# A change to a kernel

A Trainium2 kernel in raw Bass. Each change is traced through the code before it is run; then its result is given, and at the end why.

## The inputs

From the reference program:

~~~python
kernel_name = 'mk_gnn_ffn_d1_gnn_r8_162dd4'
~~~

The reference program's inputs, by name, type and shape:

~~~text
x: float32 [1250, 768]
src: int32 [21250]
dst: int32 [21250]
L0_gnn_W1: float32 [768, 2048]
L0_gnn_att_src1: float32 [4, 512]
L0_gnn_att_dst1: float32 [4, 512]
L0_gnn_b1: float32 [2048]
L0_gnn_W2: float32 [2048, 768]
L0_gnn_att_src2: float32 [1, 768]
L0_gnn_att_dst2: float32 [1, 768]
L0_gnn_b2: float32 [768]
L0_ffn_Wr: float32 [768, 8]
L0_ffn_w1: float32 [8, 768, 384]
L0_ffn_w3: float32 [8, 768, 384]
L0_ffn_w2: float32 [8, 384, 768]
L0_ffn_s1: float32 [768, 384]
L0_ffn_s3: float32 [768, 384]
L0_ffn_s2: float32 [384, 768]
~~~

## The kernel

This version passes the check below. Parts that the changes do not touch are left out, as marked.

~~~python
from contextlib import ExitStack
import numpy as np
import concourse.bass as bass
from concourse import mybir
ALU = mybir.AluOpType
ACT = mybir.ActivationFunctionType
AX = mybir.AxisListType
F32 = mybir.dt.float32
F16 = mybir.dt.float16
BF16 = mybir.dt.bfloat16
I32 = mybir.dt.int32
U32 = mybir.dt.uint32
SX = 64.0
SW = 1024.0
SA = 256.0
# ... lines 16 to 18 left out
def build(nc, x, src, dst, W1, as1, ad1, b1, W2, as2, ad2, b2, Wr, w1, w3, w2, s1, s3, s2, out):
    N, D = x.shape
    NE = src.shape[0]
    H, C = as1.shape
    E, _, INNER = w1.shape
    T = 125
    NT = N // T
    KD = D // 128
    CH = C // 128
    NCH = H * CH
# ... lines 29 to 52 left out
    assert window[0][0] >= 0 and window[-1][1] <= GT + 2 * PADT
    KT = ET + 2 * PADT
    selfs = [sorted({(c * DC) // T, (c * DC + DC - 1) // T}) for c in range(GC)]
    jobs = [[("e", t) for t in range(*window[c])] + [("s", t) for t in selfs[c]] for c in range(GC)]
# ... lines 57 to 62 stand in the diff
    def at(off, shape, dt):
        names[0] += 1
        return nc.alloc_sbuf_tensor_at(f"sb{names[0]}", list(shape), dt, offset=BASE + off)
    o_ct, o_p, o_h, o_e = 0, 25024, 75040, 116000
    CT = at(o_ct, [T, NT, N], F16)
# ... lines 68 to 73 stand in the diff
    EQ = at(o_h + 20480 + 4096, [85, 2, 2 * T], I32)
    EG = at(o_h + 20480 + 6144, [85, 2, 2 * T], F32)
    EK = at(o_h + 20480 + 8192, [85, 2, 2 * T], F32)
    OR = at(o_h + 20480, [T, RO, KC], F16)
# ... lines 78 to 84 left out
    XTR = at(o, [128, 3, 2, KD, T], F16); o += 9024
    W1S = at(o, [128, KD, 2, C], F16); o += 12288
    WST = at(o, [128, 2, D], F32); o += 6144
# ... lines 88 to 93 left out
    AR1 = at(o, [T, 2, C], F32); o += 4096
# ... lines 95 to 105 left out
    HT0 = at(o_e, [128, 2, NCH, T], F16)
    HT = [at(o_y + 8000 * b, [128, 2, NCH, T], F16) for b in range(2)]
# ... lines 108 to 112 left out
    X2 = at(o_w2s, [T, NT, D], F32)
    B2R = at(o_w2s + 30720, [T, D], F32)
    X2T = at(o_e, [128, 2, KD, N], F16)
# ... lines 116 to 125 left out
    BS = at(183040, [T, NT, 2, 6], F32)
# ... lines 127 to 130 left out
    XGT = [at(o_e + b * 9408, [128, 2, KD, SLOTS], F16) for b in range(2)]
# ... lines 132 to 150 left out
    LG = small([T, NT, E], F32)
# ... lines 152 to 157 left out
    b1c = small([128, NCH], F32)
    V2F = small([128, NCH, 2], F32)
    V2S = small([128, NCH, 2, 2], F16)
# ... lines 161 to 171 left out
    SD = small([T, NT], F32)
# ... lines 173 to 195 left out
    WRS = mid([128, KD, 2, E], F16)
    WRG = mid([128, KD, E], F32)
    MV = mid([T, NT, 2], F32)
    assert o <= 207008, o
    BS1 = at(o_h + 20480 + 14336, [T, NT, 2, 6], F32)
    MV1 = at(o_h + 20480 + 15360, [T, NT, 2], F32)
    def dram(name, shape, dt):
        return nc.dram_tensor(name, list(shape), dt, kind="Internal").ap()
    XTD = dram("xt_d", [NT, 128, 2 * KD * T], F16)
# ... lines 205 to 207 left out
    H1D = dram("h1_d", [NT, 128, 2, NCH, T], F16)
# ... lines 209 to 211 left out
    with ctx:
        PS = ctx.enter_context(nc.psum_tensor("PS", [128, 8, 512], F32))
# ... lines 214 to 220 left out
            return v[0:rows, 1024 * b:1024 * b + 2048].rearrange("p (a r) -> p a r", a=2)[
                :, :, 0:5 * (T + 1)].rearrange("p a (i n) -> p a i n", n=T + 1)[:, :, :, 0:T]
        def sem(name):
# ... lines 224 to 230 stand in the diff
        s_dve = sem("dve_step")
        s_act = sem("act_step")
        s_keys = sem("keys_made")
        s_var = sem("variance_made")
        s_sd = sem("deviation_made")
        s_xn = sem("x_normalised")
# ... lines 237 to 240 left out
        s_wst = [sem(f"weights_in_slot{b}") for b in range(2)]
        s_wh = sem("weight_hi_made")
        s_wl = sem("weight_slot_used")
# ... lines 244 to 292 left out
        s_h1s = [sem(f"h1_stored{b}") for b in range(2)]
        s_a2 = sem("al2_part_done")
        s_a2r = sem("al2_part_added")
# ... lines 296 to 301 stand in the diff
        s_h2l = sem("h2_lo")
        s_xb = sem("x_plus_bias")
        s_at2 = sem("attention2_done")
        s_x2 = sem("x2_made")
# ... lines 306 to 309 left out
        s_x2lo = sem("x2T_lo")
        s_wrl = sem("router_loaded")
        s_lg = sem("logits_done")
        s_lgm = sem("logits_shifted")
# ... lines 314 to 316 left out
        s_wgl = sem("ffn_weights_lo")
# ... lines 318 to 346 left out
        s_g1 = sem("expert_rows_added")
        s_fin = sem("out_stored")
        block = ctx.enter_context(nc.Block())
# ... lines 350 to 363 stand in the diff
        HALF = 2304
        def ffn_weights(n):
            if n == 0:
                return s1, s3, s2
            return w1[n - 1], w3[n - 1], w2[n - 1]
        @block.sync
# ... lines 370 to 383 stand in the diff
                load_w1_rows(h, range(KD))
            def load_al(h):
                if h:
                    sp.wait_ge(s_hl, NT * h)
                sp.dma_start(AR1[:, 0, :], as1[h:h + 1, :].to_broadcast([T, C])).then_inc(s_arep, 16)
                sp.dma_start(AR1[:, 1, :], ad1[h:h + 1, :].to_broadcast([T, C])).then_inc(s_arep, 16)
            def load_w1_rows(h, ks):
                for k in ks:
                    load_w(w1_use(h, k), W1[128 * k:128 * k + 128, C * h:C * h + C])
# ... lines 393 to 397 left out
            def load_xt(h, i):
                v = NT + NT * h + i
                if v - 3 < NT:
                    sp.wait_ge(s_xts[v % 3], slot_uses(v - 3))
                else:
                    sp.wait_ge(s_proj, v - 3 - NT + 1)
                if h == 0:
                    sp.wait_ge(s_xts[i % 3], slot_uses(i))
                sp.dma_start(XTR[:, v % 3].rearrange("p a k n -> p (a k n)"), XTD[i]).then_inc(s_xts[v % 3], 16)
            def load_v2(ch):
                if ch >= 3:
# ... lines 409 to 421 stand in the diff
                load_xt(0, i)
                load_v2(3 + i)
            for ch in range(3 + NT, NCH):
# ... lines 425 to 444 left out
            def store_h1(h, c):
                g = CH * h + c
                sp.wait_ge(s_y6, 3 * (g + 1))
                for part in range(2):
                    sp.dma_start(H1D[:, :, part, g, :].rearrange("j p n -> p j n"),
                                 H1O[:, g % 2, part, :].rearrange("p (j n) -> p j n", n=T)
                                 ).then_inc(s_h1s[g % 2], 16)
            sp.wait_ge(s_vp, 2 * NCH)
            chain_row(0)
            load_w1(1)
            for i in range(3):
                load_xt(1, i)
# ... lines 457 to 464 stand in the diff
                    sp.wait_ge(s_w2l, ch - 2)
                u = NCH + ch
                sp.dma_start(W2G[u % 3][:, :], W2[128 * ch:128 * ch + 128, :]).then_inc(s_w2g[u % 3], 16)
            for h in range(H):
# ... lines 469 to 479 left out
                if h + 2 < H:
                    load_al(h + 2)
                    load_w1_rows(h + 2, range(2))
                if h + 1 == H:
                    sp.wait_ge(s_h1s[0], 32 * CH * (H - 1) // 2)
                    sp.wait_ge(s_h1s[1], 32 * CH * (H - 1) // 2)
                    sp.dma_start(HT0[:, :, 0:NCH - CH, :], H1D[0, :, :, 0:NCH - CH, :]).then_inc(s_a2v, 16)
                store_h1(h, 0)
                if h + 2 < H:
                    load_w1_rows(h + 2, range(2, 4))
# ... lines 490 to 495 left out
                if h + 2 < H:
                    load_w1_rows(h + 2, range(4, KD))
                    for i in range(3):
                        load_xt(h + 2, i)
# ... lines 500 to 503 left out
                if h + 1 == H:
                    for ch in range(11, NCH):
                        load_w2(ch)
                store_h1(h, 3)
                if h + 2 < H:
                    for i in range(3, NT):
                        load_xt(h + 2, i)
            def load_ht(j):
# ... lines 512 to 518 stand in the diff
                if j >= 3:
                    sp.wait_ge(s_pj2, j - 1)
                sp.dma_start(HT[j % 2][:, :, :, :].rearrange("p a c n -> p (a c n)"),
# ... lines 522 to 532 stand in the diff
            load_masks(H, 4)
            chain_shift(H)
            for j in range(4, NT):
                load_ht(j)
            sp.wait_ge(s_pj2, NT)
            sp.dma_start(B2R[:, :], b2.rearrange("(o d) -> o d", o=1).to_broadcast([T, D])).then_inc(s_bias, 16)
            for j in range(NT):
                sp.dma_start(X2[:, j, :], x[T * j:T * j + T, :]).then_inc(x2_in[j][0], 16)
# ... lines 541 to 557 left out
            def load_ffn(n):
                for q in range(3):
                    sp.wait_ge(s_wgh, 3 * (n - 1) + q + 1)
                    sp.wait_ge(s_wgl, 3 * (n - 1) + q + 1)
# ... lines 562 to 571 left out
            for j in range(NT):
                sp.wait_ge(s_gl, j + 1)
                sp.dma_start(out[T * j:T * j + T, :], X2[:, j, :]).then_inc(s_fin, 16)
            sp.wait_ge(s_fin, 16 * NT)
        @block.gpsimd
        def _(pool):
            made = [0]
            def link(ins):
                made[0] += 1
                ins.then_inc(s_const, 1)
                pool.wait_ge(s_const, made[0])
# ... lines 583 to 600 left out
            def p_lo(h, i):
                q = NT * h + i
                pool.wait_ge(s_p5, q + 1)
                nc.gpsimd.tensor_tensor(P[:, i, 1, :], tmp(h, i)[0][:, :], P[:, i, 0, :], ALU.subtract
                                        ).then_inc(s_p6, 1)
            def h1_lo(h, c, b):
                g = CH * h + c
# ... lines 608 to 613 left out
                nc.gpsimd.tensor_tensor(H1O[:, g % 2, 1, lo:lo + n], YB[:, y % 3, 0:n],
                                        H1O[:, g % 2, 0, lo:lo + n], ALU.subtract).then_inc(s_y6, 1)
            pool.wait_ge(s_a2v, 32)
            for ch in range(NCH):
                pool.wait_ge(s_w2g[ch % 3], 16 * (ch // 3 + 1))
                for a in range(2):
                    k = 2 * ch + a
# ... lines 621 to 626 stand in the diff
                for c in range(CH):
                    if c == CH - 1 and h + 1 < H:
                        for i in range(NPRE - 2):
                            p_lo(h + 1, i)
# ... lines 631 to 638 left out
            for j in range(NT):
                pool.wait_ge(*x2_in[j])
                nc.gpsimd.tensor_tensor(X2[:, j, :], X2[:, j, :], B2R[:, :], ALU.add).then_inc(s_xb, 1)
# ... lines 642 to 653 left out
            def act_lo(n, dst, src_, hi):
                pool.wait_ge(s_ah, n + 1)
                nc.gpsimd.tensor_tensor(dst, src_, hi, ALU.subtract).then_inc(s_alo, 1)
            for m in range(KI):
                for b, (lo, w) in enumerate(BLK):
                    n = 3 * m + b
                    act_lo(n, AB[:, 1, m, lo:lo + w], SG[:, n % 2, 0:w], AB[:, 0, m, lo:lo + w])
            for j in range(NT):
                pool.wait_ge(s_sdc, j + 1)
                nc.gpsimd.tensor_tensor(X2[:, j, :], X2[:, j, :], YO[:, j % 2, :], ALU.add).then_inc(s_sdr, 1)
# ... lines 664 to 696 left out
            for q in range(GRN // 3):
                pool.wait_ge(s_wgl, 3 * E + q + 1)
# ... lines 699 to 710 left out
                    out=GRL[:, j, :], out_offset=None, in_=YD[:, :],
                    in_offset=bass.IndirectOffsetOnAxis(ap=IDX[:, 2, j:j + 1], axis=0),
                    bounds_check=E * SLOTS - 1, oob_is_err=False,
                ).then_inc(last_in[j][0], 16)
# ... lines 715 to 730 stand in the diff
                    act.wait_ge(s_att, 5 * (h - 1))
                A(HB[h % 2][:, i, 0, :], PS[0:T, 6 + i % 2, :], ACT.Copy, scale=1.0 / SW).then_inc(s_hh, 1)
            def v2_sum(k):
                act.wait_ge(s_vp, k + 1)
                A(VP[k % 2][:, :], VP[k % 2][:, :], ACT.Copy, scale=SW, accum_out=V2F[:, k // 2, k % 2:k % 2 + 1]
                  ).then_inc(s_va, 1)
            for i in range(NT):
# ... lines 738 to 741 left out
                A(XTR[:, i % 3, 0].rearrange("p (a k) n -> p a (k n)", a=2), PS[:, b:b + 2, 0:375],
                  ACT.Copy).then_inc(s_xth, 1)
                if 4 <= i < 4 + KD:
                    w1_hi(0, (i - 4,))
            k = 0
            for i in range(NT):
                h_hi(0, i)
                while k * NT < 2 * NCH * (i + 1):
                    v2_sum(k)
                    k += 1
            w1_hi(1, range(KD))
            act.sem_inc(s_ce, 1)
            with act.Fori(0, NC // GC) as g:
                for c in range(GC):
                    act.wait_ge(s_cm, 1 + g * NJ + sum(len(j) for j in jobs[:c + 1]))
                    A(CT[:, :, bass.ds((GC * g + c) * DC, DC)],
                      PS[0:T, c, 0:KC].rearrange("p (i n) -> p i n", n=DC), ACT.Copy,
                      accum_out=CS[:, bass.ds(GC * g + c, 1)]).then_inc(s_ce, 1)
            def p_branch(h, i):
# ... lines 761 to 766 left out
                A(tmp(h, i)[0][:, :], ROW[:, 1, :], ACT.Identity, bias=ALF[:, h, i:i + 1]).then_inc(s_p1, 1)
            def p_exp(h, i):
                q = NT * h + i
                act.wait_ge(s_p2, q + 1)
                A(tmp(h, i)[0][:, :], tmp(h, i)[0][:, :], ACT.Exp).then_inc(s_p3, 1)
            def p_hi(h, i):
# ... lines 773 to 776 left out
                elif h:
# ... lines 778 to 780 left out
                A(P[:, i, 0, :], tmp(h, i)[0][:, :], ACT.Copy).then_inc(s_p5, 1)
# ... lines 782 to 788 left out
            def y_step(h, c, b):
                g = CH * h + c
# ... lines 791 to 797 left out
                A(RB[:, y % 2, 0:n], YB[:, y % 3, 0:n], ACT.Relu, bias=b1c[:, g:g + 1], scale=1.0 / SX
                  ).then_inc(s_yr, 1)
                A(YB[:, y % 3, 0:n], YB[:, y % 3, 0:n], ACT.Exp, bias=b1c[:, g:g + 1], scale=1.0 / SX
                  ).then_inc(s_y2, 1)
            def y_hi(h, c, b):
                g = CH * h + c
# ... lines 804 to 809 left out
                A(H1O[:, g % 2, 0, lo:lo + n], YB[:, y % 3, 0:n], ACT.Copy).then_inc(s_y5, 1)
            def w2_hi(ch):
                if ch == 0:
                    act.wait_ge(s_p6, NT * H)
                u = NCH + ch
                act.wait_ge(s_w2g[u % 3], 16 * (u // 3 + 1))
                A(W2S[ch][:, 0, :], W2G[u % 3][:, :], ACT.Copy, scale=SW).then_inc(s_w2h, 1)
            for j in range(NT):
# ... lines 818 to 821 left out
                A(MSK[:, j % 2, :].rearrange("p (a i n) -> p a i n", a=2, n=T), blocks16(PH, T, 2 * (j % 3)),
                  ACT.Relu, bias=1.0, scale=-1.0).then_inc(s_act, 1)
                act.wait_ge(s_act, j + 1)
                A(MSK[:, j % 2, :], MSK[:, j % 2, :], ACT.Copy, scale=NEG).then_inc(s_mm, 1)
# ... lines 826 to 831 left out
            for h in range(H):
                for c in range(CH):
# ... lines 834 to 846 left out
                if h + 1 < H:
                    for i in range(NPRE, NT + NPRE):
                        if h + 2 < H:
                            h_hi(h + 2, i - NPRE)
                        if i < NT + 2:
                            p_step(h + 1, i)
            def h2_hi(j):
                act.wait_ge(s_pj2, j + 1)
                b = 2 * (j % 2)
                A(H2[j][:, 0, 0:D].rearrange("p (a n) -> p a n", a=2), PS[0:T, b:b + 2, 0:DH], ACT.Copy,
                  scale=1.0 / SW).then_inc(s_h2h, 1)
            act.wait_ge(s_w2l, NCH)
            for i in range(NT + 2):
                p_step(H, i)
                if i < NT:
                    h2_hi(i)
            def x2t_hi(i):
                act.wait_ge(s_x2t, i + 1)
                b = 2 * (i % 2)
                A(X2T[:, 0, :, T * i:T * i + T].rearrange("p (a k) n -> p a k n", a=2),
                  PS[:, b:b + 2, 0:375].rearrange("p a (k n) -> p a k n", n=T), ACT.Copy).then_inc(s_x2h, 1)
# ... lines 868 to 874 stand in the diff
            def ffn_hi(n, q):
                act.wait_ge(s_wg[q], 16 * (n + 1))
                if n == 0:
# ... lines 878 to 883 left out
                A(WS[n % 2][:, 0, HALF * q:HALF * q + HALF], (WG0 if n == 0 and q < 2 else WG)[:, HALF * q:HALF * q + HALF], ACT.Copy,
                  scale=SW).then_inc(s_wgh, 1)
# ... lines 886 to 889 left out
            act.wait_ge(s_lgm, 1)
            A(LG[:, :, :], LG[:, :, :], ACT.Exp).then_inc(s_pe, 1)
            def silu(n, w):
# ... lines 893 to 895 left out
                A(SG[:, n % 2, 0:w], PS[:, 6, 0:w], ACT.Silu, scale=1.0 / (SX * SW)).then_inc(s_sg, 1)
            def act_hi(n, dst_, w):
                act.wait_ge(s_gx, n + 1)
                A(dst_, SG[:, n % 2, 0:w], ACT.Copy).then_inc(s_ah, 1)
# ... lines 900 to 905 left out
            for j in range(NT):
# ... lines 907 to 909 left out
                A(YO[:, j % 2, :].rearrange("p (a n) -> p a n", a=2), PS[0:T, 6:8, 0:DH], ACT.Copy,
                  scale=1.0 / (SA * SW)).then_inc(s_sdc, 1)
            def xg_hi(g):
# ... lines 913 to 917 left out
                A(XGT[e % 2][:, 0, :, SC * c:SC * c + SC].rearrange("p (a k) n -> p a k n", a=2),
                  PS[:, b:b + 2, 0:3 * SC].rearrange("p a (k n) -> p a k n", n=SC), ACT.Copy).then_inc(s_xgh, 1)
            def y_out(g):
# ... lines 921 to 927 left out
                A(YO[0:SC, g % 2, :].rearrange("p (a n) -> p a n", a=2), PS[0:SC, b:b + 2, 0:DH], ACT.Copy,
                  scale=1.0 / (SA * SW)).then_inc(s_yo, 1)
# ... lines 930 to 948 left out
        def _(dve):
            V = nc.vector
            made = [0]
            def link(ins):
                made[0] += 1
                ins.then_inc(s_dve, 1)
                dve.wait_ge(s_dve, made[0])
# ... lines 956 to 964 left out
            dve.wait_ge(s_const, 15)
# ... lines 966 to 971 left out
            def norm(X, BSt, MVt, tiles, turn):
                for i in tiles:
                    for a in range(2):
                        V.bn_stats(BSt[:, i, a, :], X[:, i, DH * a:DH * a + DH]).then_inc(s_dve, 1)
                        made[0] += 1
                dve.wait_ge(s_dve, made[0])
                for i in tiles:
                    V.bn_aggr(MVt[:, i, :], BSt[:, i, :, :].rearrange("p a s -> p (a s)")).then_inc(s_dve, 1)
                    made[0] += 1
                dve.wait_ge(s_dve, made[0])
                a, b = tiles[0], tiles[-1] + 1
                V.tensor_scalar(MVt[:, a:b, 1], MVt[:, a:b, 1], EPS, None, ALU.add).then_inc(s_var, 1)
# ... lines 984 to 1000 stand in the diff
                if i == 0:
                    dve.wait_ge(s_arep, 32 * (h + 1))
                dve.wait_ge(s_hh, q + 1)
                for a in range(2):
                    V.tensor_tensor_reduce(HB[h % 2][:, i, 1, :], PS[0:T, 6 + i % 2, :], AR1[:, a, :],
                                           1.0 / (SX * SW), 0.0, ALU.mult, ALU.add, AL[:, a, h, i:i + 1]
# ... lines 1007 to 1009 left out
                V.scalar_tensor_tensor(HB[h % 2][:, i, 1, :], PS[0:T, 6 + i % 2, :], 1.0 / SW,
                                       HB[h % 2][:, i, 0, :], ALU.mult, ALU.subtract).then_inc(s_hl, 1)
            for i in range(NT):
                dve.wait_ge(s_xth, i + 1)
                b = 6 - 2 * (i % 2)
                V.tensor_tensor(XTR[:, i % 3, 1].rearrange("p (a k) n -> p a (k n)", a=2), PS[:, b:b + 2, 0:375],
                                XTR[:, i % 3, 0].rearrange("p (a k) n -> p a (k n)", a=2), ALU.subtract
                                ).then_inc(s_xtl, 1)
                if 4 <= i < 4 + KD:
                    w1_lo(0, (i - 4,))
# ... lines 1020 to 1025 left out
                h_lo(0, i)
            def chain_row(h):
                dve.wait_ge(s_alt, h + 1)
                if h:
# ... lines 1030 to 1036 stand in the diff
                    for kind, t in jobs[c]:
                        col = (t + GT * g) if kind == "e" else (KT + t + 2 * g)
                        if n == 0:
                            dve.wait_ge(s_cm, g * NJ + 1)
                        elif n >= RO and n % RG == 0:
# ... lines 1042 to 1069 left out
            dve.wait_ge(s_va, 2 * NCH)
            link(V.tensor_copy(V2S[:, :, 0, :], V2F[:, :, :]))
            link(V.tensor_tensor(V2S[:, :, 1, :], V2F[:, :, :], V2S[:, :, 0, :], ALU.subtract))
# ... lines 1073 to 1089 left out
            def chain_shift(h):
# ... lines 1091 to 1094 left out
                link(V.tensor_tensor(AA[:, 0, :], aD, MM[:, :], ALU.subtract))
                V.scalar_tensor_tensor(AA[:, 1, :], aD, SLOPE, MM[:, :], ALU.mult, ALU.subtract).then_inc(s_aa, 1)
# ... lines 1097 to 1126 left out
            def att_read(h, c):
# ... lines 1128 to 1130 left out
                for b, (lo, n) in enumerate(BLK):
# ... lines 1132 to 1134 left out
                    else:
                        y = 3 * (CH * h + c) + b
# ... lines 1137 to 1140 left out
            def y_elu(h, c, b):
                y = 3 * (CH * h + c) + b
# ... lines 1143 to 1146 left out
            def a2_add(g):
                dve.wait_ge(s_a2, g + 1)
                if g:
                    dve.wait_ge(s_a2r, g)
                V.tensor_tensor(A2C[:, :], A2C[:, :], PS[0:T, 7, 0:2 * NT], ALU.add).then_inc(s_a2r, 1)
            def w2_lo(ch):
                dve.wait_ge(s_w2h, ch + 1)
                V.scalar_tensor_tensor(W2S[ch][:, 1, :], W2G[(NCH + ch) % 3][:, :], SW, W2S[ch][:, 0, :], ALU.mult,
                                       ALU.subtract).then_inc(s_w2l, 1)
            for h in range(H):
# ... lines 1157 to 1159 left out
                if h:
                    a2_add(CH * h - 1)
                dve.wait_ge(s_rd, 3 * (h + 1))
                for c in range(CH):
# ... lines 1164 to 1175 stand in the diff
                    if c == 0 and h + 1 < H:
                        for j in range(NT):
                            chain_max(h + 1, j)
                        chain_shift(h + 1)
# ... lines 1180 to 1188 left out
            a2_add(NCH - 1)
            dve.wait_ge(s_a2r, NCH)
            link(V.tensor_scalar(AL[:, 0, H, :], A2C[:, 0:2 * NT:2], 1.0 / (SX * SW), None, ALU.mult))
            V.tensor_scalar(AL[:, 1, H, :], A2C[:, 1:2 * NT:2], 1.0 / (SX * SW), None, ALU.mult).then_inc(s_a2r, 1)
            dve.wait_ge(s_a2r, NCH + 1)
            chain_row(H)
            for j in range(NT):
                chain_max(H, j)
            chain_shift(H)
            chain_shift_rows(H)
            def h2_lo(j):
                dve.wait_ge(s_h2h, j + 1)
                b = 2 * (j % 2)
                V.memset(H2[j][:, 0, D:D + 1], 1.0).then_inc(s_h2l, 1)
                V.memset(H2[j][:, 1, D:D + 1], 0.0).then_inc(s_h2l, 1)
                V.scalar_tensor_tensor(H2[j][:, 1, 0:D].rearrange("p (a n) -> p a n", a=2),
                                       PS[0:T, b:b + 2, 0:DH], 1.0 / SW,
                                       H2[j][:, 0, 0:D].rearrange("p (a n) -> p a n", a=2), ALU.mult,
                                       ALU.subtract).then_inc(s_h2l, 1)
            for i in range(NT + 1):
# ... lines 1209 to 1211 left out
            def x2t_lo(i):
                dve.wait_ge(s_x2h, i + 1)
                b = 2 * (i % 2)
                V.tensor_tensor(X2T[:, 1, :, T * i:T * i + T].rearrange("p (a k) n -> p a k n", a=2),
                                PS[:, b:b + 2, 0:375].rearrange("p a (k n) -> p a k n", n=T),
                                X2T[:, 0, :, T * i:T * i + T].rearrange("p (a k) n -> p a k n", a=2),
                                ALU.subtract).then_inc(s_x2lo, 1)
            dve.wait_ge(s_wh, KD * H + 1)
            V.scalar_tensor_tensor(WRS[:, :, 1, :], WRG[:, :, :], SW, WRS[:, :, 0, :], ALU.mult, ALU.subtract
                                   ).then_inc(s_wl, 1)
            for j in range(NT):
# ... lines 1223 to 1225 left out
                link(V.tensor_scalar(ZZ[:, j:j + 1], ZZ[:, j:j + 1], 1.0 / SX, None, ALU.mult))
                dve.wait_ge(s_xb, j + 1)
                link(V.scalar_tensor_tensor(X2[:, j, 0:DH + 1], PS[0:T, b, 0:DH + 1], ZZ[:, j:j + 1],
                                            X2[:, j, 0:DH + 1], ALU.mult, ALU.add))
# ... lines 1230 to 1236 stand in the diff
                V.tensor_scalar(XN2[:, j % 2, :], X2[:, j, :], MV[:, j, 0:1], SD[:, j:j + 1], ALU.subtract,
                                ALU.mult).then_inc(s_xn2, 1)
                if j:
                    x2t_lo(j - 1)
            def ffn_lo(n, q):
                dve.wait_ge(s_wgh, 3 * n + q + 1)
                V.scalar_tensor_tensor(WS[n % 2][:, 1, HALF * q:HALF * q + HALF],
                                       (WG0 if n == 0 and q < 2 else WG)[:, HALF * q:HALF * q + HALF], SW,
                                       WS[n % 2][:, 0, HALF * q:HALF * q + HALF], ALU.mult, ALU.subtract
                                       ).then_inc(s_wgl, 1)
            ffn_lo(0, 0)
            x2t_lo(NT - 1)
# ... lines 1249 to 1256 stand in the diff
                            ALU.subtract).then_inc(s_lgm, 1)
            def gate_up(n, w):
                dve.wait_ge(s_sg, n + 1)
                dve.wait_ge(s_udn, n + 1)
                V.scalar_tensor_tensor(SG[:, n % 2, 0:w], PS[:, 7, 0:w], SA / (SX * SW),
                                       SG[:, n % 2, 0:w], ALU.mult, ALU.mult).then_inc(s_gx, 1)
            dve.wait_ge(s_pe, 1)
            link(V.tensor_reduce(RK[:, 0, :], LG[:, :, :], AX.X, ALU.add))
            link(V.reciprocal(RK[:, 1, :], RK[:, 0, :]))
            link(V.tensor_tensor(LG[:, :, :], LG[:, :, :], RK[:, 1, :].unsqueeze(2).to_broadcast([T, NT, E]),
                                 ALU.mult))
            for j in range(NT):
                link(V.max(M8[:, j, :], LG[:, j, :]))
                link(V.max_index(I8[:, j, :], M8[:, j, :], LG[:, j, :]))
# ... lines 1271 to 1287 left out
            link(V.tensor_tensor(LG[:, :, :], OK[1][:, :, :], WK[:, 1, :].unsqueeze(2).to_broadcast([T, NT, E]),
                                 ALU.mult))
            link(V.tensor_tensor(SS[:, :, :], SS[:, :, :], LG[:, :, :], ALU.add))
            link(V.tensor_tensor(LG[:, :, :], OK[0][:, :, :], OK[1][:, :, :], ALU.add))
            link(V.tensor_scalar(LG[:, :, :], LG[:, :, :], -1.0, None, ALU.add))
            link(V.tensor_tensor(SS[:, :, :], SS[:, :, :], LG[:, :, :], ALU.add))
            for r in range(2):
                link(V.tensor_copy(S3[:, :, E * r:E * r + E], SS[:, :, :]))
                link(V.tensor_tensor(SS[:, :, :], SS[:, :, :], S3[:, :, E * r:E * r + E], ALU.subtract))
# ... lines 1297 to 1358 left out
            def xg_lo(g):
# ... lines 1360 to 1362 left out
                V.tensor_tensor(XGT[e % 2][:, 1, :, SC * c:SC * c + SC].rearrange("p (a k) n -> p a k n", a=2),
                                PS[:, b:b + 2, 0:3 * SC].rearrange("p a (k n) -> p a k n", n=SC),
                                XGT[e % 2][:, 0, :, SC * c:SC * c + SC].rearrange("p (a k) n -> p a k n", a=2),
                                ALU.subtract).then_inc(s_xgl, 1)
            def add_back(n):
# ... lines 1368 to 1374 left out
                V.scalar_tensor_tensor(X2[:, j, :], GR[0:T, b, :], WK[:, k, j:j + 1], X2[:, j, :], ALU.mult,
# ... lines 1376 to 1397 left out
            for j in range(NT):
                dve.wait_ge(*last_in[j])
                V.scalar_tensor_tensor(X2[:, j, :], GRL[0:T, j, :], WL[:, j:j + 1], X2[:, j, :], ALU.mult, ALU.add
                                       ).then_inc(s_gl, 1)
        @block.tensor
        def _(pe):
            M = nc.tensor.matmul
            def mm3(out_, lhs, rhs, first, last):
                for a, b in ((0, 0), (0, 1), (1, 0)):
                    ins = M(out_, lhs(a), rhs(b), start=first and a + b == 0, stop=last and a == 1)
                return ins
            pe.wait_ge(s_const, 15)
            pe.wait_ge(s_keys, 1)
            for a in range(2):
                for q in range(2):
                    ins = nc.tensor.transpose(PS[0:T, 7, ET * a + 85 * q:ET * a + 85 * q + 85],
                                              EK[:, a, T * q:T * q + T], idf[0:85, 0:85])
# ... lines 1415 to 1422 stand in the diff
                for k in range(KD):
                    ins = nc.tensor.transpose(PS[:, b + k // 3, T * (k % 3):T * (k % 3) + T],
# ... lines 1425 to 1431 stand in the diff
                    if i == 0 and h == 0:
                        pe.wait_ge(s_xtl, NT)
                    if NT * h + i >= 2:
# ... lines 1435 to 1437 left out
                    if i < 2 and h:
                        pe.wait_ge(s_alc, h)
                        if h >= 2:
                            pe.wait_ge(s_a2r, CH * (h - 1) - 1)
                    for k in range(KD):
                        ins = mm3(PS[0:T, 6 + i % 2, :], lambda a: XTR[:, v % 3, a, k, :],
                                  lambda b: W1S[:, k, b, :], k == 0, k == KD - 1)
                    ins.then_inc(s_proj, 1)
            def chain_row(h):
                if h < H:
                    pe.wait_ge(s_hl, NT * (h + 1))
                else:
                    pe.wait_ge(s_a2r, NCH + 1)
# ... lines 1451 to 1460 left out
            with pe.Fori(0, NC // GC) as g:
                n = 0
                for c in range(GC):
                    pe.wait_ge(s_ce, 1 + GC * g)
                    for q, (kind, t) in enumerate(jobs[c]):
# ... lines 1466 to 1499 left out
            def att(h, c):
                a_ = 5 * h + c + 1
                t = 3 * (a_ % 2)
                if a_ >= 2:
# ... lines 1504 to 1507 left out
                    else:
                        pe.wait_ge(s_y1, 3 * (CH * h0 + c0))
                else:
                    pe.wait_ge(s_mm, NT)
                for i in range(NT):
                    if c < 0:
                        pe.wait_ge(s_p6, NT * h + i + 1)
                        for b, (lo, n) in enumerate(BLK):
                            for part in range(2):
                                ins = M(PS[:, t + b, 0:n], ones[:, :], P[:, i, part, lo:lo + n],
# ... lines 1518 to 1523 stand in the diff
                            for b, (lo, n) in enumerate(BLK):
                                ins = M(PS[:, t + b, 0:n], hb[:, i, pa, 128 * c:128 * c + 128],
                                        P[:, i, pb, lo:lo + n], start=i == 0 and pa + pb == 0,
                                        stop=i == NT - 1 and pa == 1)
                        if c == CH - 1 and i < NT - 1:
                            ins.then_inc(s_pf, 1)
                ins.then_inc(s_att, 1)
            def al2(g):
                pe.wait_ge(s_y6, 3 * (g + 1))
                if g:
                    pe.wait_ge(s_a2r, g)
                if g % CH == CH - 1 or g == 0:
                    pe.wait_ge(s_hl, NT * min(H, g // CH + (3 if g else 2)))
                for j in range(NT):
                    ins = mm3(PS[0:T, 7, 2 * j:2 * j + 2], lambda a: H1O[:, g % 2, a, T * j:T * j + T],
                              lambda b: V2S[:, g, b, :], True, True)
                ins.then_inc(s_a2, 1)
            for h in range(H):
                att(h, -1)
                if h + 1 < H:
                    chain_row(h + 1)
                if h:
# ... lines 1546 to 1553 stand in the diff
            for j in range(NT):
                ht = HT[j % 2]
                if j == 0:
# ... lines 1557 to 1567 stand in the diff
                        pe.wait_ge(s_w2l, ch + 1)
# ... lines 1569 to 1580 stand in the diff
                if i >= 2:
                    pe.wait_ge(s_x2lo, i - 1)
                b = 2 * (i % 2)
                for k in range(KD):
                    ins = nc.tensor.transpose(PS[:, b + k // 3, T * (k % 3):T * (k % 3) + T],
                                              XN2[:, i % 2, 128 * k:128 * k + 128], idf[0:T, 0:T])
                ins.then_inc(s_x2t, 1)
            pe.wait_ge(s_aac, H + 1)
            for j in range(NT):
                if j >= 2:
                    pe.wait_ge(s_x2, j - 1)
                b = 4 + 2 * (j % 2)
                for i in range(NT):
                    if j == 0:
                        pe.wait_ge(s_p6, NT * H + i + 1)
                        pe.wait_ge(s_h2l, 3 * (i + 1))
                    for q, (lo, n) in enumerate(((0, DH + 1), (DH + 1, DH))):
                        ins = mm3(PS[0:T, b + q, 0:n], lambda a: P[:, i, a, T * j:T * j + T],
                                  lambda r: H2[i][:, r, lo:lo + n], i == 0, i == NT - 1)
# ... lines 1600 to 1612 stand in the diff
                    pe.wait_ge((s_sg, s_gx)[q], n)
                for k in range(KD):
                    ins = mm3(PS[:, 6 + q, 0:w],
                              lambda a: wb[:, a, HALF * q + INNER * k + 128 * m:HALF * q + INNER * k + 128 * m + 128],
                              lambda r: rhs(r, k), k == 0, k == KD - 1)
# ... lines 1618 to 1630 left out
            def down(lhs, wb, o_):
                for q in range(2):
                    for m in range(KI):
                        ins = mm3(o_(q), lambda a: lhs(a, m),
# ... lines 1635 to 1647 stand in the diff
                            rank_rows(3 * (n - RANK_FROM) + r)
                if n == 2:
                    pe.wait_ge(s_s3, 1)
                    for v, S_ in enumerate((S3, O3[0], O3[1])):
                        for j in range(NT):
# ... lines 1653 to 1658 stand in the diff
                if j:
                    pe.wait_ge(s_sdc, j)
                down(lambda a, m: AB[:, a, m, T * j:T * j + T], WS[0], lambda q: PS[0:T, 6 + q, 0:DH]
                     ).then_inc(s_sd3, 1)
# ... lines 1663 to 1673 left out
            def rows_T(g):
# ... lines 1675 to 1680 left out
                for k in range(KD):
# ... lines 1682 to 1686 left out
            for e in range(E):
                wb = WS[(e + 1) % 2]
                pe.wait_ge(s_xgl, 4 * (e + 1))
                pe.wait_ge(s_wgl, 3 * (e + 2) - 1)
# ... lines 1691 to 1697 left out
                for c in range(4):
# ... lines 1699 to 1702 left out
                    if c == 0:
                        pe.wait_ge(s_alo, 9 + KI * (e + 1))
                        pe.wait_ge(s_gx, 9 + KI * (e + 1))
                        pe.wait_ge(s_wgl, 3 * (e + 2))
# ... lines 1707 to 1715 left out
def kernel(**inputs):
# ... lines 1717 to 1726 left out
    for i, (shape, dtype) in enumerate(_OUTS):
# ... lines 1728 to 1732 left out
~~~

## The check

Each version is built for the chip and then run in the instruction-level simulator with its race detector on. The run must end, and the outputs must be finite and agree with the reference within bounds. A version can fail by a data race, a semaphore race, a deadlock, NaN or inf, wrong values, a read of memory that it has not written, or a refusal by the build. The simulator fills memory that was never written with NaN and refuses most reads of bytes that still belong to an earlier tile. The race detector takes semaphore waits and drains, with what follows from them, as order. Queue order serves between TensorE's matmuls and transposes, except in the row-tile case below; on another engine it does not order a compute instruction's write after an earlier compute instruction's read, whatever the distance. It also counts as data races, when nothing orders them, two engines on one PSUM bank and 32-partition quadrant, reads included; two matmuls from different row tiles of one tiling mode into one bank and quadrant; and two Pool instructions in which different Q7 cores both read or both write the same 16 partitions, the cores being counted from each operand's start partition. A wait on an engine's compute instruction covers its earlier compute instructions. Most reads of SBUF or PSUM bytes last written under another tensor's name are refused, padding included.

## Change 1, to the kernel above

~~~diff
--- before.py
+++ after.py
@@ -57,6 +57,7 @@
     NJ = sum(len(j) for j in jobs)
     KA = KT + NT
     TOTAL = NE + N
+    PIECES = [(0, 2), (2, 5), (5, NT)]
     OLP = -(-KA // NT)
     BASE = 16512
     names = [0]
@@ -68,6 +69,7 @@
     P = at(o_p, [T, NT, 2, N], F16)
     OL = at(o_p, [T, KA, T], F16)
     XA = at(o_p, [T, NT, D], F32)
+    W1F = at(o_p + 30720, [128, KD, C], F32)
     HB = [at(o_h + b * 20480, [T, NT, 2, C], F16) for b in range(2)]
     ED = at(o_h + 20480, [85, 2, 2, T], I32)
     EF = at(o_h + 20480 + 2048, [85, 2, 2 * T], F32)
@@ -224,7 +226,7 @@
             return ctx.enter_context(nc.semaphore(name))
         s_const = sem("consts_made")
         s_edges = sem("edges_loaded")
-        s_x = [sem(f"x_loaded{b}") for b in range(2)]
+        s_x = [sem(f"x_loaded{b}") for b in range(3)]
         s_bias = sem("biases_loaded")
         s_once = sem("keys_then_total_on_tensor_engine")
         s_a2v = sem("a2_loaded")
@@ -296,6 +298,7 @@
         s_w2g = [sem(f"w2_in_slot{b}") for b in range(3)]
         s_w2h = sem("w2_hi")
         s_w2l = sem("w2_lo")
+        s_h0 = sem("h1_last_head_loaded")
         s_ht = [sem(f"h1_loaded{b}") for b in range(2)]
         s_pj2 = sem("projection2_done")
         s_h2h = sem("h2_hi")
@@ -350,14 +353,19 @@
         last_in = [(s_xg[j], 16 * (E * 4 // XGN + 1)) for j in range(XGN)]
         last_in += [(s_ggl[j], 16) for j in range(NT - XGN)]
         def w1_use(h, k):
-            return KD * h + k
+            return KD * (h - 1) + k
+        def w1_in(h, k):
+            if h == 0:
+                return W1F[:, k, :], s_wst[0], 16
+            u = w1_use(h, k)
+            return WST[:, u % 2, 0:C], s_wst[u % 2], 16 * (u // 2 + 1 + (1 - u % 2))
         def tmp(h, i):
             q = NT * h + i
             if h < H:
                 return TMP[q % 4], q - 3
             return TMP[i % 3], max(q - 2, NT * H)
         x2_in = [(s_xts[b], 16 * (len(range(b, NT + NT * H, 3)) + 1)) for b in range(3)]
-        x2_in += [(s_wst[b], 16 * (KD * H // 2 + 1)) for b in range(2)]
+        x2_in += [(s_wst[b], 16 * (KD * (H - 1) // 2 + 2 - b)) for b in range(2)]
         x2_in += [(s_w2g[b], 16 * (len(range(b, 2 * NCH, 3)) + 1)) for b in range(3)]
         x2_in += [(s_h1s[b], 16 * (NCH + 1)) for b in range(2)]
         NPRE = 4
@@ -370,14 +378,14 @@
         def _(sp):
             sp.dma_start(ED[:, 0], src.rearrange("(a q p) -> q a p", a=2, p=T)).then_inc(s_edges, 16)
             sp.dma_start(ED[:, 1], dst.rearrange("(a q p) -> q a p", a=2, p=T)).then_inc(s_edges, 16)
-            for b in range(2):
-                sp.dma_start(XA[:, 5 * b:5 * b + 5, :],
-                             x[5 * T * b:5 * T * b + 5 * T, :].rearrange("(i p) d -> p i d", p=T)).then_inc(s_x[b], 16)
+            for n, (a, b) in enumerate(PIECES):
+                sp.dma_start(XA[:, a:b, :], x[T * a:T * b, :].rearrange("(i p) d -> p i d", p=T)
+                             ).then_inc(s_x[n], 16)
+            sp.dma_start(W1F[:, :, :], W1[:, 0:C].rearrange("(k p) c -> p k c", p=128)).then_inc(s_wst[0], 16)
             with nc.allow_non_contiguous_dma(reason="one small column load"):
                 sp.dma_start(b1c[:, :], b1.rearrange("(c p) -> p c", p=128)).then_inc(s_bias, 16)
             def load_w(u, view):
-                if u >= 2:
-                    sp.wait_ge(s_wl, u - 1)
+                sp.wait_ge(s_wl, KD + max(u - 1, 0))
                 sp.dma_start(WST[:, u % 2, 0:view.shape[1]], view).then_inc(s_wst[u % 2], 16)
             def load_w1(h):
                 load_al(h)
@@ -409,13 +417,10 @@
                     sp.wait_ge(s_vp, 2 * (ch - 2))
                 sp.dma_start(WV[ch % 3][:, :], W2[128 * ch:128 * ch + 128, :]).then_inc(s_w2g[ch % 3], 16)
             load_al(0)
-            load_w1_rows(0, range(2))
             sp.dma_start(A2R[:, 0, :], as2.to_broadcast([128, D])).then_inc(s_a2v, 16)
             sp.dma_start(A2R[:, 1, :], ad2.to_broadcast([128, D])).then_inc(s_a2v, 16)
             for i in range(NT):
                 store_xt(i)
-                if 4 <= i < 4 + KD - 2:
-                    load_w1_rows(0, (i - 2,))
             for ch in range(3):
                 load_v2(ch)
             for i in range(NT):
@@ -457,8 +462,10 @@
             for j in range(NT):
                 sp.wait_ge(s_mm, j + 1)
                 sp.dma_start(MSKD[j], MSK[:, j % 2, :]).then_inc(s_ms[j % 2], 16)
+            for i in range(3, 6):
+                load_xt(1, i)
             chain_shift(0)
-            for i in range(3, NT):
+            for i in range(6, NT):
                 load_xt(1, i)
             def load_w2(ch):
                 if ch >= 3:
@@ -512,7 +519,7 @@
                 if j == 0:
                     for b in range(2):
                         sp.wait_ge(s_h1s[b], 16 * NCH)
-                    sp.dma_start(HT0[:, :, NCH - CH:NCH, :], H1D[0, :, :, NCH - CH:NCH, :]).then_inc(s_ht[0], 16)
+                    sp.dma_start(HT0[:, :, NCH - CH:NCH, :], H1D[0, :, :, NCH - CH:NCH, :]).then_inc(s_h0, 16)
                     return
                 if j == 1:
                     sp.wait_ge(s_a2, NCH)
@@ -522,11 +529,11 @@
                              H1D[j].rearrange("p a c n -> p (a c n)")).then_inc(s_ht[j % 2], 16)
             load_ht(0)
             load_ht(1)
+            load_ht(2)
             sp.wait_ge(s_w2l, NCH)
             for t in range(4):
                 load_masks(H, t)
             sp.wait_ge(s_pj2, 1)
-            load_ht(2)
             chain_row(H)
             load_ht(3)
             sp.wait_ge(s_mu, NT * H + 2)
@@ -621,6 +628,11 @@
                     if k >= 2:
                         pool.wait_ge(s_va, k - 1)
                     nc.gpsimd.tensor_tensor(VP[a][:, :], WV[ch % 3][:, :], A2R[:, a, :], ALU.mult).then_inc(s_vp, 1)
+            for k in range(KD):
+                w = w1_in(1, k)[0]
+                pool.wait_ge(s_wh, KD + k + 1)
+                link(nc.gpsimd.tensor_scalar(w, w, SW, None, ALU.mult))
+                nc.gpsimd.tensor_tensor(W1S[:, k, 1, :], w, W1S[:, k, 0, :], ALU.subtract).then_inc(s_wl, 1)
             for i in range(NT):
                 p_lo(0, i)
             for h in range(H):
@@ -715,16 +727,16 @@
         @block.scalar
         def _(act):
             A = nc.scalar.activation
-            for b in range(2):
-                act.wait_ge(s_var, b + 1)
-                A(SD[:, 5 * b:5 * b + 5], MV1[:, 5 * b:5 * b + 5, 1], ACT.Sqrt).then_inc(s_sd, 1)
+            for n, (a, b) in enumerate(PIECES):
+                act.wait_ge(s_var, n + 1)
+                A(SD[:, a:b], MV1[:, a:b, 1], ACT.Sqrt).then_inc(s_sd, 1)
             def w1_hi(h, ks):
                 for k in ks:
                     if h and k == 0:
                         act.wait_ge(s_proj, NT * h)
-                    u = w1_use(h, k)
-                    act.wait_ge(s_wst[u % 2], 16 * (u // 2 + 1))
-                    A(W1S[:, k, 0, :], WST[:, u % 2, 0:C], ACT.Copy, scale=SW).then_inc(s_wh, 1)
+                    w, arrived, value = w1_in(h, k)
+                    act.wait_ge(arrived, value)
+                    A(W1S[:, k, 0, :], w, ACT.Copy, scale=SW).then_inc(s_wh, 1)
             def h_hi(h, i):
                 act.wait_ge(s_proj, NT * h + i + 1)
                 if h >= 2 and i == 0:
@@ -868,7 +880,7 @@
             act.wait_ge(s_wrl, 16)
             A(WRS[:, :, 0, :], WRG[:, :, :], ACT.Copy, scale=SW).then_inc(s_wh, 1)
             for j in range(NT):
-                act.wait_ge(s_var, 3 + j)
+                act.wait_ge(s_var, len(PIECES) + 1 + j)
                 A(SD[:, j:j + 1], MV[:, j, 1:2], ACT.Sqrt).then_inc(s_sd, 1)
                 if j:
                     x2t_hi(j - 1)
@@ -984,17 +996,16 @@
                 dve.wait_ge(s_sd, turn)
                 link(V.reciprocal(SD[:, a:b], SD[:, a:b]))
                 link(V.tensor_scalar(SD[:, a:b], SD[:, a:b], SX, None, ALU.mult))
-            for b in range(2):
-                dve.wait_ge(s_x[b], 16)
-                norm(XA, BS1, MV1, range(5 * b, 5 * b + 5), b + 1)
-                for i in range(5 * b, 5 * b + 5):
+            for n, (a, b) in enumerate(PIECES):
+                dve.wait_ge(s_x[n], 16)
+                norm(XA, BS1, MV1, range(a, b), n + 1)
+                for i in range(a, b):
                     V.tensor_scalar(XA[:, i, :], XA[:, i, :], MV1[:, i, 0:1], SD[:, i:i + 1], ALU.subtract,
                                     ALU.mult).then_inc(s_xn, 1)
             def w1_lo(h, ks):
                 for k in ks:
-                    u = w1_use(h, k)
                     dve.wait_ge(s_wh, KD * h + k + 1)
-                    V.scalar_tensor_tensor(W1S[:, k, 1, :], WST[:, u % 2, 0:C], SW, W1S[:, k, 0, :], ALU.mult,
+                    V.scalar_tensor_tensor(W1S[:, k, 1, :], w1_in(h, k)[0], SW, W1S[:, k, 0, :], ALU.mult,
                                            ALU.subtract).then_inc(s_wl, 1)
             def h_lo(h, i):
                 q = NT * h + i
@@ -1030,7 +1041,6 @@
                     dve.wait_ge(s_aad, 16 * h)
                 V.tensor_copy(TR[0:NT, :], PS[0:NT, 6, 0:T]).then_inc(s_alc, 1)
             chain_row(0)
-            w1_lo(1, range(KD))
             with dve.Fori(0, NC // GC) as g:
                 n = 0
                 for c in range(GC):
@@ -1164,12 +1174,14 @@
                     if c == CH - 1 and h + 1 < H:
                         for i in range(NPRE):
                             p_step(h + 1, i)
+                    if c == CH - 1:
+                        a2_add(CH * h + c - 1)
                     att_read(h, c)
                     for b in range(3):
                         y_elu(h, c, b)
                     if c == 1 and h + 1 < H:
                         chain_shift_rows(h + 1)
-                    if c:
+                    if 0 < c < CH - 1:
                         a2_add(CH * h + c - 1)
                     if c < 3 and h + 2 < H:
                         w1_lo(h + 2, range(2 * c, 2 * c + 2))
@@ -1230,7 +1242,7 @@
                 V.scalar_tensor_tensor(X2[:, j, DH + 1:D], PS[0:T, b + 1, 0:DH - 1], ZZ[:, j:j + 1],
                                        X2[:, j, DH + 1:D], ALU.mult, ALU.add).then_inc(s_x2, 1)
                 dve.wait_ge(s_x2, j + 1)
-                norm(X2, BS, MV, (j,), 3 + j)
+                norm(X2, BS, MV, (j,), len(PIECES) + 1 + j)
                 if j >= 2:
                     dve.wait_ge(s_x2t, j - 1)
                     dve.wait_ge(s_xns[j % 2], 16 * (j // 2))
@@ -1249,8 +1261,8 @@
             ffn_lo(0, 1)
             ffn_lo(0, 2)
             dve.wait_ge(s_lg, 1)
-            dve.wait_ge(s_const, 22)
-            link(V.tensor_scalar(LG[:, :, :], PS[0:T, 7, 0:NT * E].rearrange("p (j e) -> p j e", e=E),
+            dve.wait_ge(s_const, 22 + KD)
+            link(V.tensor_scalar(LG[:, :, :], PS[0:T, 5, 0:NT * E].rearrange("p (j e) -> p j e", e=E),
                                  1.0 / (SX * SW), None, ALU.mult))
             link(V.tensor_reduce(RK[:, 0, :], LG[:, :, :], AX.X, ALU.max))
             V.tensor_tensor(LG[:, :, :], LG[:, :, :], RK[:, 0, :].unsqueeze(2).to_broadcast([T, NT, E]),
@@ -1415,8 +1427,6 @@
             ins.then_inc(s_once, 1)
             for i in range(NT):
                 pe.wait_ge(s_xn, i + 1)
-                if i == 0:
-                    pe.wait_ge(s_xn, NT)
                 if i >= 2:
                     pe.wait_ge(s_xtl, i - 1)
                 b = 6 - 2 * (i % 2)
@@ -1425,7 +1435,7 @@
                                               XA[:, i, 128 * k:128 * k + 128], idf[0:T, 0:T])
                 ins.then_inc(s_xT, 1)
             def proj(h, tiles=range(NT)):
-                pe.wait_ge(s_wl, w1_use(h, KD - 1) + 1)
+                pe.wait_ge(s_wl, KD * (h + 1))
                 for i in tiles:
                     v = NT + NT * h + i
                     pe.wait_ge(s_xts[v % 3], 16 * (v // 3 + 1))
@@ -1518,6 +1528,8 @@
                                         start=i == 0 and part == 0, stop=i == NT - 1 and part == 1)
                     else:
                         hb = HB[h % 2]
+                        if c and i == 7:
+                            al2(CH * h + c - 1)
                         if c == 2 and i == 5 and h + 1 < H:
                             chain_shift(h + 1)
                         for pa, pb in ((0, 0), (0, 1), (1, 0)):
@@ -1546,8 +1558,6 @@
                     al2(CH * h - 1)
                 for c in range(CH):
                     att(h, c)
-                    if c:
-                        al2(CH * h + c - 1)
                 if h + 2 < H:
                     pe.wait_ge(s_aac, h + 2)
                     proj(h + 2)
@@ -1557,11 +1567,10 @@
                     ht = HT0
                     pe.wait_ge(s_a2v, 48)
                     pe.wait_ge(s_y1, 3 * NCH)
-                elif j == 1:
-                    pe.wait_ge(s_ht[1], 16)
                 else:
-                    pe.wait_ge(s_ht[j % 2], 16 * (j // 2 + 1))
-                    pe.wait_ge(s_h2l, 3 * (j - 1))
+                    pe.wait_ge(s_ht[j % 2], 16 * ((j + 1) // 2))
+                    if j >= 2:
+                        pe.wait_ge(s_h2l, 3 * (j - 1))
                 b = 2 * (j % 2)
                 for ch in range(NCH):
                     if j == 0:
@@ -1569,12 +1578,12 @@
                         if ch == NCH - CH:
                             al2(NCH - 1)
                             chain_row(H)
-                            pe.wait_ge(s_ht[0], 16)
+                            pe.wait_ge(s_h0, 16)
                     for q in range(2):
                         ins = mm3(PS[0:T, b + q, 0:DH], lambda a: ht[:, a, ch, :],
                                   lambda r: W2S[ch][:, r, DH * q:DH * q + DH], ch == 0, ch == NCH - 1)
                 ins.then_inc(s_pj2, 1)
-                if j == 1:
+                if j == 3:
                     chain_shift(H)
             def x2_T(i):
                 pe.wait_ge(s_xn2, i + 1)
@@ -1600,13 +1609,20 @@
                 ins.then_inc(s_at2, 1)
                 if j:
                     x2_T(j - 1)
+            def logits(j):
+                for k in range(KD):
+                    ins = mm3(PS[0:T, 5, E * j:E * j + E], lambda a: X2T[:, a, k, T * j:T * j + T],
+                              lambda r: WRS[:, k, r, :], k == 0, k == KD - 1)
+                return ins
+            pe.wait_ge(s_wl, KD * H + 1)
+            pe.wait_ge(s_x2, NT - 1)
+            pe.wait_ge(s_x2lo, NT - 2)
+            for j in range(NT - 2):
+                logits(j)
             x2_T(NT - 1)
             pe.wait_ge(s_x2lo, NT)
-            pe.wait_ge(s_wl, KD * H + 1)
-            for j in range(NT):
-                for k in range(KD):
-                    ins = mm3(PS[0:T, 7, E * j:E * j + E], lambda a: X2T[:, a, k, T * j:T * j + T],
-                              lambda r: WRS[:, k, r, :], k == 0, k == KD - 1)
+            for j in range(NT - 2, NT):
+                ins = logits(j)
             ins.then_inc(s_lg, 1)
             def gate_or_up(n, q, wb, rhs, w, m):
                 if n:
@@ -1635,13 +1651,11 @@
                                   lambda r: wb[:, r, 2 * HALF + D * m + DH * q:2 * HALF + D * m + DH * q + DH],
                                   m == 0, m == KI - 1)
                 return ins
-            pe.wait_ge(s_wgl, 3)
+            pe.wait_ge(s_wgl, 2)
             for n in range(9):
                 m, b = divmod(n, 3)
                 lo, w = BLK[b]
                 for q in range(2):
-                    if n == 0 and q == 1:
-                        pe.wait_ge(s_lgm, 1)
                     gate_or_up(n, q, WS[0], lambda r, k: X2T[:, r, k, lo:lo + w], w, m)
                     if n >= RANK_FROM:
                         for r in ((0,), (1, 2))[q]:
@@ -1653,6 +1667,7 @@
                             ins = nc.tensor.transpose(PB[0:24, col16(2 * v, j):col16(2 * v, j) + T], S_[:, j, :],
                                                       idb[0:T, 0:T])
                         ins.then_inc(s_s3t, 1)
+            pe.wait_ge(s_wgl, 3)
             pe.wait_ge(s_alo, 9)
             pe.wait_ge(s_gx, 9)
             for j in range(NT):
~~~

### Trace

1. Hunks in order.
- `PIECES` (0,2),(2,5),(5,10); `W1F` at o_p+30720; `s_x` becomes three; `s_h0` is new.
- `w1_use` shifts by one head; `w1_in` and the `x2_in` counts on `s_wst` follow.
- SP: x in three DMAs, one `W1F` DMA, new `load_w` wait, head 0 row loads gone, `load_xt(1,3..5)` before `chain_shift(0)`, `load_ht(2)` earlier.
- Pool: low half of head 1's W1, `s_wl` and `s_const` increments.
- ACT: pieces, `w1_in`, `s_var` offset.
- DVE: pieces, `w1_lo(1)` removed, `a2_add` before `att_read` at c=3, `s_const` 28, logits from bank 5.
- PE: `s_xn` NT wait dropped, `s_wl` KD*(h+1), `al2` inside `att` at i=7, `s_ht` counts, `chain_shift(H)` after j=3 instead of j=1, `logits` into bank 5, `s_wgl` 2 then 3.

2. Sizes. `HT` is 8000 B per slot at 500·NCH, so NCH=16, and with CH=4, H=4. T=125, NT=10, D=768, KD=6, C=512. `XA` takes 30720 B; `W1F` takes 12288 B, offsets 30720 to 43008 of the 50000 B of `P`. It clears `XA` and stays below o_h. `OL` shares the range. Its writing lines are left out; OLP columns per tile suggest pieces, and offset 30720 would be reached near piece 6. By then DVE has waited `s_hh` for earlier tiles, which follows `s_wl`≥6, hence the `W1F` reads. Nothing printed contradicts order.

3. `s_wst`. `W1F` brings `s_wst[0]` to 16. u=0 is issued after `s_wl`≥6, so after all six head 0 uses, and lands at 32: `16*(0+1+1)`=32. u=1 gives 16 on the other semaphore. u=2 waits 7 (u=0 used), value 48. u=6 waits 11 (u=4 used). For `x2_in`: slot 0 holds 1+9 loads, plus one = 11 = 9+2; slot 1 is 9+1 = 10. Counts agree.

4. Could two engines race on `s_wl`? DVE gives 1..6. Pool waits `s_wh`≥7, which ACT reaches after `s_proj`≥10, after PE's `s_wl`≥6. Pool gives 7..12. DVE's `w1_lo(2)` waits `s_wh`≥13, behind `s_proj`≥20, behind `s_wl`≥12. The chain separates the three groups.

5. Pool's new operands are SBUF only, all starting at partition 0. ACT's read of `w` precedes the in-place multiply through `s_wh`; `link` orders multiply against subtract. Six links lift the later DVE target from 22 to 28, as written. Fixed `s_const` waits on lines left out are not visible.

6. Dropped `pe.wait_ge(s_xn, NT)`: tile 0's transposes write banks 6 and 7, and bank 7 held the key transposes. The DVE reader must lie in lines 966 to 971, before `norm`, as `s_xn`≥1 covers earlier DVE instructions. Tiles 0 and 1 need 1 and 2; tile 2 adds `s_xtl`≥1. DVE gets there with only what PE has issued ahead of these waits.

7. Piece counts: `s_var` and `s_sd` take 3 increments, then 4+j. `norm(..., len(PIECES)+1+j)` and ACT's wait match for j=0 (4) and j=9 (13).

8. `al2` in `att(h,c)` at i=7. For h=0, c=1: `al2(0)` needs `s_y6`≥3, chunk 0. For c=2: `al2(1)` needs `s_a2r`≥1; DVE does `a2_add(0)` at c=1 after `chain_shift_rows(1)`, and PE issues `chain_shift(1)` at i=5, before i=7. For c=3: `al2(2)` needs `s_a2r`≥2, given at DVE c=2. DVE's early `a2_add(2)` needs `s_a2`≥3, given at i=7 of the same `att`. Only tiles 0 and 1 of P are wanted by the preceding `p_step` calls, before i=7. Bank 7 is apart from the open groups in 0 to 5, so the zero region of `start` leaves them alone. ACT's exact `y_hi` order is left out.

9. Early `load_ht(2)` targets `HT[0]`; j=0 reads `HT0` at o_e, so it need not be finished. `s_h1s` at 16·NCH and `s_a2` at NCH cover H1O's readers. PE counts: j=2 → 16·(3//2)=16, j=3 → 32, j=4 → 32. These match loads 2, 3, 4.

10. `chain_shift(H)` on PE now follows j=3. What must PE pass first? At j=2 the new branch has `if j >= 2: pe.wait_ge(s_h2l, 3 * (j - 1))`, so `s_h2l`≥3. That semaphore rises only in `h2_lo`, three per call.

11. Who gives `h2_lo(0)`? DVE's order is `chain_row(H)`, the `chain_max` loop, `chain_shift(H)`, `chain_shift_rows(H)`, and only then `def h2_lo` and the loop that can call it. Does `chain_shift_rows(H)` wait for PE? Its body is left out. Printed evidence: DVE's `chain_shift` computes `AA` and raises `s_aa`; PE has a `chain_shift` of its own, and PE waits `s_aac` before reusing bank 6 in `proj(h + 2)`, the same shape as `chain_row`, where DVE copies bank 6 into `TR` and raises `s_alc`. The rows step is thus the DVE copy of PE's transposed `AA`. In the head loop it sits at DVE c=1 and meets PE's c=2, i=5.

12. The cycle then reads: PE at j=2 waits `s_h2l`≥3; DVE stands in `chain_shift_rows(H)` until PE issues `chain_shift(H)`; PE does that only after j=3. Before the change it was issued after j=1, just ahead of the first `s_h2l` wait.

13. Is there another way out? `h2_lo(0)` also waits `s_h2h`≥1, and ACT runs `p_step(H, 0)` before `h2_hi(0)`. `p_branch` reads `ROW[:, 1, :]`, likely fed by SP's `chain_shift(H)`, which stands downstream of the same PE transposes. SP's `load_ht(3)` waits `s_pj2`≥2, satisfied after j=1, and does not help. No path frees PE.

14. `logits` in bank 5: the last user is attention tile 8 (banks 4, 5), read by `s_x2`≥9, which is waited. Gate and up banks 6 and 7 have `s_x2`'s later step behind `x2_T(NT-1)` and `s_x2lo` NT. `down` reads the third weight block after `s_wgl`≥3. No fault there.

15. Weighing. Every earlier place closes on the printed lines, save small unseen parts. The moved `chain_shift(H)` forms a cycle among PE and DVE (and probably ACT) on every schedule, resting only on what `chain_shift_rows` waits for. The run is expected to stop in the second layer's projection at j=2.

Verdict before the run: it deadlocks (chance of passing: 8 in 100).

### Result

The version deadlocked.

~~~text
DeadlockException: Deadlock detected!
simulate(): machine quiescent with 50 timeline(s) still parked — deadlock:
  core 0 I-1198: parked on SemWait { wait: SyncWait { sync_type: semaphore, id: 162, ant_name: Some("p_hi"), wait_mode: sem_ge_imm, wait_value: Some(41), wait_reg: None }, receive_overhead_ns: 35 }
  core 0 I-2580: parked on SemWait { wait: SyncWait { sync_type: semaphore, id: 156, ant_name: Some("shift_rows_broadcast"), wait_mode: sem_ge_imm, wait_value: Some(80), wait_reg: None }, receive_overhead_ns: 4 }
  core 0 I-4643: parked on SemWait { wait: SyncWait { sync_type: semaphore, id: 153, ant_name: Some("shifts_transposed"), wait_mode: sem_ge_imm, wait_value: Some(5), wait_reg: None }, receive_overhead_ns: 11 }
  core 0 I-574: parked on SemWait { wait: SyncWait { sync_type: semaphore, id: 154, ant_name: Some("shift_rows_made"), wait_mode: sem_ge_imm, wait_value: Some(5), wait_reg: None }, receive_overhead_ns: 0 }
[cut]
~~~

## Trying a fix

Step 12 found this cycle. Value 5 on "shifts_transposed" and on "shift_rows_made" is H + 1, 80 on "shift_rows_broadcast" is 16 * 5, and 41 on "p_hi" is NT * H + 1 (Pool's `p_lo`). All four stand downstream of PE's late `chain_shift(H)`. PE's own line is cut.

~~~diff
--- before.py
+++ after.py
@@ -1584,5 +1584,5 @@
                                   lambda r: W2S[ch][:, r, DH * q:DH * q + DH], ch == 0, ch == NCH - 1)
                 ins.then_inc(s_pj2, 1)
-                if j == 3:
+                if j == 1:
                     chain_shift(H)
             def x2_T(i):
~~~

PE now issues `chain_shift(H)` after j=1, before its first `s_h2l` wait at j=2, so DVE can pass `chain_shift_rows(H)` and reach `h2_lo(0)`. j=2 is the last tile too late for it. SP's early `load_ht(2)` and the new `s_ht` counts stay. The risk left is a fault later in the program that the deadlock hid, such as the logits in bank 5 or the dropped `s_lgm` wait beside left-out users of PSUM. Chance of passing: 90 in 100.

The patched version passed the check.

The pass confirms that issuing `chain_shift(H)` after j=1 removes the deadlock; the patched version was not run on a chip. It cures the fault and gives up the move past tiles 2 and 3; the rest of the change stays. Ahead of the `s_h2l` wait at j=2 would serve equally. "j=2 is the last tile too late" is false: it is the first. Tying `p_hi` and the other rows to their engines rests on left-out lines.

## Why change 1 failed

The deciding rule, that a wait can never be met when its increment needs work that stands behind that wait in the waiting engine's own queue, comes from the code. Here DVE gives the increment of `s_h2l`, but only after PE's `chain_shift(H)`, which stands behind PE's wait. What kept the kernel alive was the place of `if j == 1: chain_shift(H)`, ahead of the first `s_h2l` wait. The Trainium skill's page on debugging hangs names unsatisfiable waits as a cause of hangs, so a chip would hang too (not run).

The trace in hindsight. The verdict was right, and by the real cause. Steps 10 to 12 decided it. Step 11 inferred the wait in the left-out body of `chain_shift_rows`; the message and the pass of the patched version bear it out. Step 13's guess about ACT's row is supported by the wait for 80.

Steps 2 and 6 leaned on unseen lines (the writes of `OL`, the reader of bank 7). The patched version keeps those parts, and its pass shows no fault there in the simulator.

To carry over. When a block of work is moved later in an engine's queue, list every wait it now stands behind, and check that no engine must first receive that block's result to satisfy one of them.
